# A change to a kernel

A Trainium2 kernel in raw Bass. Each change is traced through the code before it is run; then its result is given, and at the end why.

## The inputs

From the reference program:

~~~python
kernel_name = 'mk_xattn_seq_d1_seqx_r4_30b351'
~~~

The reference program's inputs, by name, type and shape:

~~~text
x: float32 [128, 128, 320]
ctx_2048: float32 [128, 128, 512]
L0_xattn_to_q_w: float32 [320, 320]
L0_xattn_to_k_w: float32 [512, 320]
L0_xattn_to_v_w: float32 [512, 320]
L0_xattn_to_k_object_w: float32 [512, 320]
L0_xattn_to_v_object_w: float32 [512, 320]
L0_xattn_to_k_others_w: float32 [512, 320]
L0_xattn_to_v_others_w: float32 [512, 320]
L0_xattn_to_k_ip_w: float32 [512, 320]
L0_xattn_to_v_ip_w: float32 [512, 320]
L0_xattn_to_out_w: float32 [320, 320]
L0_xattn_to_out_b: float32 [320]
~~~

## The kernel

This version passes the check below. Parts that the changes do not touch are left out, as marked.

~~~python
import concourse.bass as bass
from concourse import mybir
from contextlib import ExitStack
B, S, T = 128, 128, 128
C, CA = 320, 512
H = 20
D = C // H
SEGS = [(0, 77), (77, 81), (81, 85), (85, 128)]
NSEG = len(SEGS)
SCALE = 1.0 / float(D) ** 0.5
P = 128
NB = 4
G = B // NB
RG = 32
NRG = P // RG
UH = 16
UNITS = [(0, 0), (1, 0), (2, None), (0, 1), (1, 1)]
NU = len(UNITS)
PT_OF = [0, 1, 2, 0, 1]
QH = 4
NCH = UH // QH
VW = 2 * D
CK = CA // P
CX = 3
MKV = 2 * C // P
MK = 3
CT = C - 2 * P
SMALL = [1, 2]
LARGE = [0, 3]
W0 = SEGS[0][1] + SEGS[0][1] % 2
SA, SE = SEGS[SMALL[0]][0], SEGS[SMALL[-1]][1]
NSM = SE - SA
N_SMALL = len(SMALL) * MKV
N_CONSTS = 2
N_PADS = 3
FIRST = [("q", 0), ("q", 1), ("q", 2), ("kv", 0), ("kv", 1), ("kv", 2)]
SEQ = [("kv", 3), ("kv", 4), ("q", 0), ("v", 0), ("v", 1), ("q", 1), ("kv", 0), ("v", 2), ("v", 3), ("q", 2),
       ("kv", 1), ("kv", 2)]
LAST = [job for job in SEQ if job not in FIRST]
RING = [("tr", 0, 0), ("tr", 0, 1), ("tr", 0, 2), ("y", 0, 0), ("tr", 0, 3),
# ... lines 41 to 44 left out
LAST_SLOTS = 5
def live(i, n):
    return not isinstance(i, int) or 0 <= i < n
def job_count(g, job):
    body = g - 1 if job in FIRST else g
    if isinstance(body, int) and body == -1:
        return FIRST.index(job) + 1
    order = LAST if isinstance(body, int) and body == G - 1 else SEQ
    return body * len(SEQ) + len(FIRST) + order.index(job) + 1
def bank_of(g, job):
    if isinstance(g, int) and (g == 0 and job in FIRST or g == G - 1 and job in LAST):
        return (FIRST if job in FIRST else LAST).index(job) % 2
    return SEQ.index(job) % 2
def unit_of(g, n):
    return (g + n // NU, n % NU) if n >= 0 else (g - 1, n + NU)
def place_of(s, h):
    m, j, ab = h // 8, h % 8 // 2, h % 2
    if m < 2:
        return PT_OF[m + 3 * (s // 2)], 4 * j + 2 * (s % 2) + ab
    return PT_OF[2], 4 * (j + 2 * (s // 2)) + 2 * (s % 2) + ab
def xattn_kernel(nc: bass.Bass, x, xT, cT, cT_small, wq, wk, wv, wko, wvo, wkt, wvt, wki, wvi, wo, bo, out):
    fp32 = mybir.dt.float32
    fp32r = mybir.dt.float32r
    ALU = mybir.AluOpType
    ACT = mybir.ActivationFunctionType
    AX = mybir.AxisListType
    small_scr = nc.dram_tensor("small_scratch", [G, P, MKV * NB * NSM], fp32, kind="Internal").ap()
    with ExitStack() as stack:
        def sb(name, shape, dt=fp32):
            return stack.enter_context(nc.sbuf_tensor(name, shape, dt))
        def banks(name, n=1):
            return stack.enter_context(nc.psum_tensor(name, [P, n * 512], fp32))
        def sem(name):
            return stack.enter_context(nc.semaphore(name))
        x_raw = sb("x_raw", [P, CX, NB * S])
        x_hi = sb("x_hi", [P, CX, NB * S], fp32r)
        x_lo = sb("x_lo", [P, CX, NB * S], fp32r)
        c_in = sb("c_in", [P, CK, NB, T])
        c0 = [sb(f"c0_{i}", [P, CK, NB, W0], fp32r) for i in range(2)]
        x_res = sb("x_res", [P, 2, C])
        vT = sb("vT", [P, 3, NB, T])
        w_q2 = sb("w_q2", [P, 3, CT])
        w3 = sb("w3", [P, CK, 2 * C])
        w0 = [sb(f"w0_{i}", [P, CK, 2 * C], fp32r) for i in range(2)]
        w_q = [sb(f"w_q{i}", [P, 3, 2 * P], fp32r) for i in range(2)]
        w_o = [sb(f"w_o{i}", [P, 3, C], fp32r) for i in range(2)]
        small = sb("small", [P, MKV, NB, NSM])
        c_few = sb("c_few", [P, CK, NB * B])
        ident = sb("ident", [P, P])
        parity = sb("parity", [P, 2])
        q_T = [sb("q_T0", [P, NB * S]), sb("q_T1", [P, NB * S]), sb("q_T2", [P, NB // 2 * S])]
        k_T = [sb("k_T0", [P, 2, NB, T]), sb("k_T1", [P, 2, NB, T]), sb("k_T2", [P, 2, NB // 2, T])]
        m_seg = sb("m_seg", [P, UH, NSEG])
        probs = sb("probs", [P, NU * UH, T])
        pT = sb("pT", [P, 3 * UH, S])
        v_new = sb("v_new", [P, NB, C])
        v_pad = sb("v_pad", [P, NB, H, VW])
        l_seg = sb("l_seg", [P, UH, NSEG])
        rl = sb("rl", [P, NU, UH, NSEG])
        oT_raw = sb("oT_raw", [P, 2, 3, S])
        oT = [sb(f"oT{i}", [P, 2, 3, S], fp32r) for i in range(2)]
        y_all = sb("y_all", [P, 3 * C])
        y = y_all[:, 0:2 * C].rearrange("p (i c) -> p i c", i=2)
        probs_flat = probs[:, :, :].rearrange("p h t -> p (h t)")
        at_small = 2 * UH * T
        n_small = len(SMALL) * CK * 2 * C
        w_small = probs_flat[:, at_small:at_small + n_small].rearrange("p (s k c) -> p s k c", s=len(SMALL), k=CK)
        few_a = probs_flat[:, at_small + n_small:at_small + n_small + 2 * NB * B].rearrange("p (k n) -> p k n", k=2)
        few_b = vT[:, 1:3, :, :].rearrange("p k b t -> p k (b t)")
        small_all = pT[:, :, :].rearrange("p h s -> p (h s)")[:, 0:G * MKV * NB * NSM]\
            .rearrange("p (g m b t) -> p g m b t", g=G, m=MKV, b=NB)
        wq_raw = v_new[:, 0:3, :]
        wo_raw = y_all[:, 0:3 * C].rearrange("p (k c) -> p k c", k=3)
        v_flat = v_pad[:, :, :, :].rearrange("p b h w -> p (b h w)")
        w0_raw = v_flat.rearrange("p (k c) -> p k c", k=CK)
        s_ps = banks("s_ps", NRG)
        s_rows = s_ps[:, :].rearrange("p (j s a t) -> p j s a t", j=NRG, s=2, a=2)
        s_heads = s_ps[:, :].rearrange("p (h t) -> p h t", h=UH)
        job_ps = [banks(f"job_ps{i}") for i in range(2)]
        ring_ps = [banks(f"ring_ps{i}") for i in range(2)]
        w_q_loaded = sem("w_q_loaded")
        w_q2_loaded = sem("w_q2_loaded")
        w_q2_padded = sem("w_q2_padded")
        w_kv_loaded = [sem(f"w_kv_loaded{i}") for i in range(2)]
        w_o_loaded = sem("w_o_loaded")
        c_few_loaded = sem("c_few_loaded")
        w_few_loaded = [sem(f"w_few_loaded{i}") for i in range(2)]
        consts_made = sem("consts_made")
        pads_made = sem("pads_made")
        ident_made = sem("ident_made")
        parity_made = sem("parity_made")
        v_pad_cleared = sem("v_pad_cleared")
        x_loaded = sem("x_loaded")
        c_loaded = sem("c_loaded")
        x_hi_made = sem("x_hi_made")
        x_lo_made = sem("x_lo_made")
        w_hi_made = sem("w_hi_made")
        w_lo_made = sem("w_lo_made")
        w0_hi_made = sem("w0_hi_made")
        w0_lo_made = sem("w0_lo_made")
        c_hi_made = sem("c_hi_made")
        c_lo_made = sem("c_lo_made")
        small_filled = sem("small_filled")
        small_freed = sem("small_freed")
        small_stored = sem("small_stored")
        small_rest_stored = sem("small_rest_stored")
        small_loaded = sem("small_loaded")
        job_filled = sem("job_filled")
        job_emptied = sem("job_emptied")
        v_spread = sem("v_spread")
        res_loaded = [sem(f"res_loaded{i}") for i in range(2)]
        s_filled = sem("s_filled")
        max_reduced = sem("max_reduced")
        shifted = sem("shifted")
        exp_done = sem("exp_done")
        l_made = sem("l_made")
        rl_made = sem("rl_made")
        scaled = sem("scaled")
        tr_filled = sem("tr_filled")
        tr_copied = sem("tr_copied")
        pv_filled = sem("pv_filled")
# ... lines 166 to 173 left out
        block = stack.enter_context(nc.Block())
        def after(eng, s, value):
            if not isinstance(value, int) or value > 0:
                eng.wait_ge(s, value)
        def groups(eng, slot, begun=0):
            def body(g, at=0):
                for n in range(at, NU):
                    slot(g, n)
            body(0, begun)
            with eng.Fori(1, G - 3) as g:
                body(g)
            for g in range(G - 3, G):
                body(g)
            for n in range(LAST_SLOTS):
                slot(G, n)
        seg_w = [(wk, wv), (wko, wvo), (wkt, wvt), (wki, wvi)]
        N_W_Q = 3
        W_FIRST = [(wq_raw[:, 0:2, 0:2 * P], w_q[0][:, 0:2, :]), (wq_raw[P - CT:P, 2, 0:2 * P], w_q[0][P - CT:P, 2, :]),
                   (wq_raw[0:CT, 2, 0:2 * P], w_q[1][0:CT, 2, :])]
        W_SECOND = [(wq_raw[:, 0:2, 0:2 * P], w_q[0][:, 0:2, :], w_q[1][:, 0:2, :]),
                    (wq_raw[0:CT, 2, 0:2 * P], w_q[1][0:CT, 2, :], w_q[0][0:CT, 2, :])]
        @block.sync
        def _(sp):
            def load_c(g):
                if not (isinstance(g, int) and g == 0):
                    sp.wait_ge(job_filled, job_count(g - 1, ("kv", MKV - 1)))
                sp.dma_start(c_in[:, :, :, :].rearrange("p k b t -> p k (b t)"), cT[g]).then_inc(c_loaded, 16)
            def load_small(g):
                if isinstance(g, int) and g == 1:
                    sp.wait_ge(small_stored, 16)
                elif isinstance(g, int) and g == 2:
                    sp.wait_ge(small_rest_stored, 16)
                sp.dma_start(small[:, :, :, :].rearrange("p m b t -> p (m b t)"), small_scr[g]).then_inc(small_loaded, 16)
            def load_x(g):
                if not (isinstance(g, int) and g == 0):
                    sp.wait_ge(job_filled, job_count(g - 1, ("q", 2)))
                sp.dma_start(x_raw[:, :, :], xT[g]).then_inc(x_loaded, 16)
            def load_res(b, i):
                sp.dma_start(x_res[:, i, :], x[b]).then_inc(res_loaded[i], 16)
            def finish(g, s):
                b = g * NB + s
                if live(b, B):
                    sp.wait_ge(y_made, b + 1)
                    sp.dma_start(out[b], y[:, s % 2, :]).then_inc(y_stored[s % 2], 16)
                    if live(b + 2, B):
                        load_res(b + 2, s % 2)
            def load_w(dst, s, which, loaded):
                sp.dma_start(dst[:, :, which * C:(which + 1) * C],
                             seg_w[s][which].rearrange("(k p) c -> p k c", p=P)).then_inc(loaded, 16)
            sp.dma_start(wq_raw[:, 0:2, :], wq[0:2 * P, :].rearrange("(k p) c -> p k c", p=P)).then_inc(w_q_loaded, 16)
            for at in (0, P - CT):
                sp.dma_start(wq_raw[at:at + CT, 2, :], wq[2 * P:C, :]).then_inc(w_q_loaded, 16)
            load_x(0)
            sp.dma_start(w_q2[:, 0:2, :], wq[0:2 * P, 2 * P:C].rearrange("(k p) c -> p k c", p=P)).then_inc(w_q2_loaded, 16)
            sp.dma_start(w_q2[0:CT, 2, :], wq[2 * P:C, 2 * P:C]).then_inc(w_q2_loaded, 16)
            sp.dma_start(c_few[:, :, :], cT_small[0]).then_inc(c_few_loaded, 16)
            for i in range(len(SMALL)):
                load_w(w_small[:, i, :, :], SMALL[i], 0, w_few_loaded[0])
            sp.dma_start(few_a, cT_small[1][:, 0:2, :]).then_inc(c_few_loaded, 16)
            sp.dma_start(few_b, cT_small[1][:, 2:4, :]).then_inc(c_few_loaded, 16)
            load_c(0)
            for s in LARGE:
                load_w(w0_raw if s == 0 else w3, s, 0, w_kv_loaded[0])
            for i in range(len(SMALL)):
                load_w(w_small[:, i, :, :], SMALL[i], 1, w_few_loaded[1])
            for s in LARGE:
                load_w(w0_raw if s == 0 else w3, s, 1, w_kv_loaded[1])
            load_x(1)
            sp.dma_start(wo_raw[:, 0:2, :], wo[0:2 * P, :].rearrange("(k p) c -> p k c", p=P)).then_inc(w_o_loaded, 16)
            sp.dma_start(wo_raw[0:CT, 2, :], wo[2 * P:C, :]).then_inc(w_o_loaded, 16)
            sp.wait_ge(pads_made, N_PADS)
            sp.dma_start(wo_raw[CT:CT + 1, 2, :], bo.rearrange("(a c) -> a c", a=1)).then_inc(w_o_loaded, 16)
            for i in range(2):
                load_res(i, i)
            sp.wait_ge(small_freed, N_SMALL)
            sp.dma_start(small_scr[1], small_all[:, 1, :, :, :].rearrange("p m b t -> p (m b t)")).then_inc(small_stored, 16)
            sp.dma_start(small_scr[2:G].rearrange("g p n -> p g n"),
                         small_all[:, 2:G, :, :, :].rearrange("p g m b t -> p g (m b t)")).then_inc(small_rest_stored, 16)
            def body(g):
                if live(g + 1, G):
                    load_c(g + 1)
                    load_small(g + 1)
                for s in range(3):
                    finish(g - 1, s)
                if live(g + 2, G):
                    load_x(g + 2)
                finish(g - 1, 3)
            body(0)
            with sp.Fori(1, G - 3) as g:
                body(g)
            for g in range(G - 3, G):
                body(g)
            for s in range(NB):
                finish(G - 1, s)
            for i in range(2):
                sp.wait_ge(y_stored[i], 16 * B // 2)
        @block.gpsimd
        def _(pool):
            pool.memset(ident[:, :], 0.0).then_inc(consts_made, 1)
            pool.memset(vT[0:P - CT, 0, :, :], 0.0).then_inc(consts_made, 1)
            pool.wait_ge(consts_made, N_CONSTS)
            pool.affine_select(out=ident[:, :], in_=ident[:, :], compare_op=ALU.not_equal, fill=1.0, base=0,
                               pattern=[[-1, P]], channel_multiplier=1).then_inc(ident_made, 1)
            def c_low(g, i):
                pool.wait_ge(c_hi_made, (g - 1) * 2 + i + 1)
                a = 2 * i
                pool.tensor_tensor(c0[1][:, a:a + 2, :, :].rearrange("p k b t -> p (k b) t"),
                                   c_in[:, a:a + 2, :, 0:W0].rearrange("p k b t -> p (k b) t"),
                                   c0[0][:, a:a + 2, :, :].bitcast(fp32).rearrange("p k b t -> p (k b) t"), ALU.subtract)\
                    .then_inc(c_lo_made, 1)
            def x_low(g, k):
                pool.wait_ge(x_hi_made, (g - 1) * CX + k + 1)
                pool.tensor_tensor(x_lo[:, k, :], x_raw[:, k, :], x_hi[:, k, :].bitcast(fp32), ALU.subtract)\
                    .then_inc(x_lo_made, 1)
            def scale(g, u):
                n = g * NU + u
                pool.wait_ge(rl_made, n + 1)
                pr = probs[:, u * UH:(u + 1) * UH, :]
                r = rl[:, u, :, :]
                for s in LARGE:
                    a, e = SEGS[s]
                    pool.tensor_tensor(pr[:, :, a:e], pr[:, :, a:e], r[:, :, s:s + 1].broadcast_to((P, UH, e - a)), ALU.mult)
                v = pr[:, :, SA:SE].rearrange("p h (a t) -> p h a t", a=len(SMALL))
                rs = r[:, :, SMALL[0]:SMALL[-1] + 1].rearrange("p h (a t) -> p h a t", t=1)
                pool.tensor_tensor(v, v, rs.broadcast_to((P, UH, len(SMALL), NSM // len(SMALL))), ALU.mult)\
                    .then_inc(scaled, 1)
            def oT_low(g, s):
                b = g * NB + s
                pool.wait_ge(oT_hi_made, b + 1)
                pool.tensor_tensor(oT[1][:, s % 2, :, :], oT_raw[:, s % 2, :, :], oT[0][:, s % 2, :, :].bitcast(fp32),
                                   ALU.subtract).then_inc(oT_lo_made, 1)
            for n, (raw, first, second) in enumerate(W_SECOND):
                pool.wait_ge(w_hi_made, len(W_FIRST))
                after(pool, w_lo_made, n)
                pool.tensor_tensor(second, raw, first.bitcast(fp32), ALU.subtract).then_inc(w_lo_made, 1)
            for k in range(CX):
                x_low(1, k)
            for m in range(MKV):
                pool.wait_ge(w0_hi_made, m + 1)
                pool.tensor_tensor(w0[1][:, :, m * P:(m + 1) * P], w0_raw[:, :, m * P:(m + 1) * P],
                                   w0[0][:, :, m * P:(m + 1) * P].bitcast(fp32), ALU.subtract).then_inc(w0_lo_made, 1)
            pool.wait_ge(wo_hi_made, 1)
            pool.tensor_tensor(w_o[1][:, :, :], wo_raw[:, :, :], w_o[0][:, :, :].bitcast(fp32), ALU.subtract)\
                .then_inc(wo_lo_made, 1)
            def slot(g, n):
                if live(g, G):
                    scale(g, n)
                if n == 0:
                    if live(g - 1, G):
                        oT_low(g - 1, 1)
                    if live(g + 1, G) and not (isinstance(g, int) and g == 0):
                        x_low(g + 1, 1)
                        x_low(g + 1, 2)
                if n == 1:
                    if isinstance(g, int) and g == 0:
                        pool.wait_ge(job_filled, job_count(0, ("kv", MKV - 1)))
                        pool.wait_ge(w0_lo_made, MKV)
                        pool.memset(v_flat, 0.0).then_inc(v_pad_cleared, 1)
                    if live(g + 1, G):
                        c_low(g + 1, 0)
                        c_low(g + 1, 1)
                if n == 2 and live(g - 1, G):
                    oT_low(g - 1, 2)
                    oT_low(g - 1, 3)
                if n == 4:
                    if live(g, G):
                        oT_low(g, 0)
                    if live(g + 2, G):
                        x_low(g + 2, 0)
            groups(pool, slot)
        @block.scalar
        def _(act):
            def evacuate(g, job):
                kind, i = job
                ps = job_ps[bank_of(g, job)]
                tokens = ps[:, :].rearrange("p (b t) -> p b t", b=NB)
                act.wait_ge(job_filled, job_count(g, job))
                if kind == "v":
                    after(act, v_spread, (g - 1) * NB + i + 1)
                    act.activation(v_new[:, i, :], ps[:, P - CT:3 * P], ACT.Copy).then_inc(job_emptied, 1)
                elif kind == "q":
                    after(act, s_filled, (g - 1) * NU + (4, 5, 3)[i])
                    act.activation(q_T[i][:, :], ps[:, 0:(NB * S, NB * S, NB // 2 * S)[i]], ACT.Copy).then_inc(job_emptied, 1)
                elif i < 2:
                    after(act, s_filled, (g - 1) * NU + (4, 5)[i])
                    act.activation(k_T[i][:, 0, :, :], tokens, ACT.Copy, scale=parity[:, 0:1])
                    act.activation(k_T[i][:, 1, :, :], tokens, ACT.Copy, scale=parity[:, 1:2]).then_inc(job_emptied, 1)
                elif i == 2:
                    after(act, s_filled, (g - 1) * NU + 3)
                    for a in range(2):
                        for half in range(2):
                            at = half * CT
                            act.activation(k_T[2][at:at + CT, a, :, :], tokens[0:CT, 2 * half:2 * half + 2, :], ACT.Copy,
                                           scale=parity[0:CT, a:a + 1])
                    act.activation(vT[CT:P, 0, :, :], tokens[CT:P, :, :], ACT.Copy).then_inc(job_emptied, 1)
                else:
                    act.activation(vT[:, i - 2, :, :], tokens, ACT.Copy).then_inc(job_emptied, 1)
            def c_high(g, i):
                act.wait_ge(c_loaded, (g + 1) * 16)
                act.activation(c0[0][:, 2 * i:2 * i + 2, :, :], c_in[:, 2 * i:2 * i + 2, :, 0:W0], ACT.Copy).then_inc(c_hi_made, 1)
            def x_high(g, k):
                if k == 0:
                    act.wait_ge(x_loaded, (g + 1) * 16)
                    if not (isinstance(g, int) and g == 1):
                        act.wait_ge(job_filled, job_count(g - 1, ("q", 1)))
                act.activation(x_hi[:, k, :], x_raw[:, k, :], ACT.Copy).then_inc(x_hi_made, 1)
            def exponent(g, u):
                act.wait_ge(shifted, g * NU + u + 1)
                pr = probs[:, u * UH:(u + 1) * UH, :]
                act.activation(pr, pr, ACT.Exp, scale=SCALE).then_inc(exp_done, 1)
            def copy_pT(g, n, q):
                gg, u = unit_of(g, n - 1)
                if not live(gg, G):
                    return
                act.wait_ge(tr_filled, NCH * (gg * NU + u) + q + 1)
                if q == 0:
                    if isinstance(gg, int) and (gg, u) == (0, 0):
                        act.wait_ge(small_stored, 16)
                        act.wait_ge(small_rest_stored, 16)
                    after(act, pv_filled, gg * NB + (0 if u < 3 else 2))
                h = PT_OF[u] * UH + q * QH
                ring = ring_ps[RING.index(("tr", n, q)) % 2]
                act.activation(pT[:, h:h + QH, :], ring[:, :].rearrange("p (h s) -> p h s", h=QH), ACT.Copy)\
                   .then_inc(tr_copied, 1)
            def copy_oT(g, n, s):
                b = g * NB + s
                ring = ring_ps[RING.index(("pv", n, s)) % 2]
                act.wait_ge(pv_filled, b + 1)
                after(act, oT_lo_made, b - 1)
                act.activation(oT_raw[:, s % 2, 0:2, :], ring[:, 0:2 * S].rearrange("p (k s) -> p k s", k=2), ACT.Copy)
                act.activation(oT_raw[0:CT, s % 2, 2, :], ring[0:CT, 2 * S:3 * S], ACT.Copy).then_inc(oT_copied, 1)
            def oT_high(g, s):
                b = g * NB + s
                act.wait_ge(oT_copied, b + 1)
                after(act, y_filled, b - 1)
                act.activation(oT[0][:, s % 2, :, :], oT_raw[:, s % 2, :, :], ACT.Copy).then_inc(oT_hi_made, 1)
            def spread(g, i):
                act.wait_ge(job_emptied, job_count(g, ("v", i)))
                if isinstance(g, int) and (g, i) == (0, 0):
                    act.wait_ge(v_pad_cleared, 1)
                after(act, pv_filled, (g - 1) * NB + i + 1)
                dst = v_pad[:, i, :, :].rearrange("p (a e) (f d) -> p a (e f) d", e=2, f=2)
                act.activation(dst[:, :, 0:4:3, :], v_new[:, i, :].rearrange("p (a e d) -> p a e d", e=2, d=D), ACT.Copy)\
                   .then_inc(v_spread, 1)
            act.wait_ge(w_q_loaded, 16 * N_W_Q)
            for raw, first in W_FIRST:
                act.activation(first, raw, ACT.Copy).then_inc(w_hi_made, 1)
            act.wait_ge(w_lo_made, len(W_SECOND))
            act.wait_ge(consts_made, N_CONSTS)
            act.wait_ge(pads_made, N_PADS)
            act.wait_ge(parity_made, 2)
            for i in range(3):
                evacuate(0, ("q", i))
            for k in range(CX):
                x_high(1, k)
            evacuate(0, ("kv", 0))
            exponent(0, 0)
            for i in range(2):
                act.wait_ge(w_kv_loaded[i], 16 * 2)
            for m in range(MKV):
                act.activation(w0[0][:, :, m * P:(m + 1) * P], w0_raw[:, :, m * P:(m + 1) * P], ACT.Copy)\
                   .then_inc(w0_hi_made, 1)
            evacuate(0, ("kv", 1))
            evacuate(0, ("kv", 2))
            act.wait_ge(w_o_loaded, 16 * 3)
            act.activation(w_o[0][:, :, :], wo_raw[:, :, :], ACT.Copy).then_inc(wo_hi_made, 1)
            def slot(g, n):
                nxt, u = unit_of(g, n + 1)
# ... lines 442 to 473 left out
                if n == 2:
                    if live(g - 1, G):
                        oT_high(g - 1, 2)
                        oT_high(g - 1, 3)
                    if live(g + 1, G):
                        evacuate(g + 1, ("q", 1))
                    copy_pT(g, n, 0)
                    if live(g, G):
                        spread(g, 0)
                    copy_pT(g, n, 1)
                    if live(g, G):
                        spread(g, 1)
                    if live(g + 1, G):
                        evacuate(g + 1, ("kv", 0))
                    copy_pT(g, n, 2)
                    if live(g, G):
                        evacuate(g, ("v", 2))
                    copy_pT(g, n, 3)
                    if live(g, G):
                        evacuate(g, ("v", 3))
                if n == 3:
                    if live(g + 1, G):
                        evacuate(g + 1, ("q", 2))
                    copy_pT(g, n, 0)
                    if live(g, G):
                        spread(g, 2)
                        spread(g, 3)
                    if live(g + 1, G):
                        evacuate(g + 1, ("kv", 1))
                    copy_pT(g, n, 1)
                    copy_pT(g, n, 2)
                    copy_pT(g, n, 3)
                if n == 4:
                    if live(g + 1, G):
                        evacuate(g + 1, ("kv", 2))
                    if live(g, G):
                        copy_oT(g, n, 0)
# ... lines 511 to 523 left out
        def _(dve):
            def reduce_max(g, u):
                dve.wait_ge(s_filled, g * NU + u + 1)
                for k in LARGE:
                    a, e = SEGS[k]
                    dve.tensor_reduce(m_seg[:, :, k:k + 1], s_heads[:, :, a:e], axis=AX.X, op=ALU.max).then_inc(max_reduced, 1)
                dve.tensor_reduce(m_seg[:, :, SMALL[0]:SMALL[-1] + 1],
                                  s_heads[:, :, SA:SE].rearrange("p h (a t) -> p h a t", a=len(SMALL)),
                                  axis=AX.X, op=ALU.max).then_inc(max_reduced, 1)
# ... lines 533 to 547 left out
            def sum_up(g, u):
                n = g * NU + u
                pr = probs[:, u * UH:(u + 1) * UH, :]
                dve.wait_ge(exp_done, n + 1)
                after(dve, rl_made, n)
                for s in LARGE:
                    a, e = SEGS[s]
                    dve.tensor_reduce(l_seg[:, :, s:s + 1], pr[:, :, a:e], axis=AX.X, op=ALU.add)
                dve.tensor_reduce(l_seg[:, :, SMALL[0]:SMALL[-1] + 1],
                                  pr[:, :, SA:SE].rearrange("p h (a t) -> p h a t", a=len(SMALL)),
                                  axis=AX.X, op=ALU.add).then_inc(l_made, 1)
            def invert(g, u):
                n = g * NU + u
                dve.wait_ge(l_made, n + 1)
                after(dve, scaled, n - NU + 1)
                dve.reciprocal(rl[:, u, :, :], l_seg[:, :, :]).then_inc(rl_made, 1)
            def add_residual(g, s):
                b = g * NB + s
                ring = ring_ps[RING.index(("y", s, s)) % 2]
                dve.wait_ge(y_filled, b + 1)
                dve.wait_ge(res_loaded[s % 2], (g * (NB // 2) + s // 2 + 1) * 16)
                if isinstance(g, int) and g == 0 and s < 2:
                    dve.wait_ge(wo_lo_made, 1)
                after(dve, y_stored[s % 2], (g * (NB // 2) + s // 2) * 16)
                dve.tensor_tensor(y[:, s % 2, :], ring[:, 0:C], x_res[:, s % 2, :], ALU.add).then_inc(y_made, 1)
            dve.memset(w_q2[CT:P, 2, :], 0.0).then_inc(w_q2_padded, 1)
            dve.memset(wo_raw[CT:P, 2, :], 0.0).then_inc(pads_made, 1)
            dve.memset(oT_raw[CT:P, :, 2, :], 0.0).then_inc(pads_made, 1)
            dve.wait_ge(pads_made, N_PADS - 1)
            dve.memset(oT_raw[CT:CT + 1, :, 2, :], 1.0).then_inc(pads_made, 1)
            dve.wait_ge(ident_made, 1)
            heads = ident[:, :].rearrange("p (r a d) -> p a r d", a=2, d=D)
            for a in range(2):
                dve.tensor_reduce(parity[:, a:a + 1], heads[:, a, :, :], axis=AX.XY, op=ALU.add).then_inc(parity_made, 1)
            def copy_small(m):
                for i in range(len(SMALL)):
                    n = len(SMALL) * m + i
                    dve.wait_ge(small_filled, n + 1)
                    k = SEGS[SMALL[i]][0] - SA
                    dve.tensor_copy(small_all[:, :, m, :, k:k + NB].rearrange("p g b t -> p t g b"),
                                    ring_ps[n % 2][:, :].rearrange("p (t g b) -> p t g b", t=NB, g=G)).then_inc(small_freed, 1)
            def slot(g, n):
                nxt, u = unit_of(g, n + 1)
                if live(nxt, G):
                    reduce_max(nxt, u)
                    shift(nxt, u)
                if live(g, G):
                    sum_up(g, n)
                    invert(g, n)
                if n > 0 and live(g - 1, G):
                    add_residual(g - 1, n - 1)
# ... lines 599 to 604 left out
            copy_small(3)
            copy_small(4)
            groups(dve, slot, 1)
        @block.tensor
        def _(pe):
            def small_jobs(m):
                pe.wait_ge(c_few_loaded, 16 * 3)
                pe.wait_ge(w_few_loaded[0], 16 * len(SMALL))
                if m >= 2:
                    pe.wait_ge(w_few_loaded[1], 16 * len(SMALL))
                for i in range(len(SMALL)):
                    n = len(SMALL) * m + i
                    after(pe, small_freed, n - 1)
                    for k in range(CK):
                        few = c_few[:, k, :] if i == 0 else few_a[:, k, :] if k < 2 else few_b[:, k - 2, :]
                        last = pe.matmul(ring_ps[n % 2][:, :], w_small[:, i, k, m * P:(m + 1) * P], few,
                                         start=(k == 0), stop=(k == CK - 1))
                    last.then_inc(small_filled, 1)
            def wait_bank(g, job):
                after(pe, job_emptied, job_count(g, job) - 2)
            def context_last(g, i):
                job = ("kv", i)
                wait_bank(g, job)
                dst = job_ps[bank_of(g, job)][:, :].rearrange("p (b t) -> p b t", b=NB)
                if i == 0:
                    pe.wait_ge(c_loaded, (g + 1) * 16)
                if isinstance(g, int) and g == 0:
                    pe.wait_ge(w_kv_loaded[0], 16 * 2)
                    if i >= 2:
                        pe.wait_ge(w_kv_loaded[1], 16 * 2)
                a, e = SEGS[3]
                for k in range(CK):
                    pe.matmul(dst[:, :, a:e], w3[:, k, i * P:(i + 1) * P], c_in[:, k, :, a:e], start=(k == 0),
                              stop=(k == CK - 1))
            def context_first(g, i):
                job = ("kv", i)
                dst = job_ps[bank_of(g, job)][:, :].rearrange("p (b t) -> p b t", b=NB)
                m = slice(i * P, (i + 1) * P)
                if isinstance(g, int) and g == 0:
                    a, e = SEGS[0]
                    for k in range(CK):
                        pe.matmul(dst[:, :, a:e], w0_raw[:, k, m], c_in[:, k, :, a:e], start=(k == 0), stop=(k == CK - 1))
                    pe.wait_ge(small_freed, len(SMALL) * (i + 1))
                    few = small_all[:, 0, i, :, :]
                else:
                    if i == 0:
                        pe.wait_ge(c_lo_made, g * 2)
                        if isinstance(g, int) and g == 1:
                            pe.wait_ge(w0_lo_made, MKV)
                        pe.wait_ge(small_loaded, g * 16)
                    for k in range(CK):
                        for a, c in ((0, 0), (0, 1), (1, 0)):
                            pe.matmul(dst[:, :, 0:W0], w0[a][:, k, m], c0[c][:, k, :, :],
                                      start=(k == 0 and (a, c) == (0, 0)), stop=(k == CK - 1 and (a, c) == (1, 0)))
                    few = small[:, i, :, :]
                pe.matmul(dst[:, :, SA:SE], ident[:, :], few, start=True, stop=True).then_inc(job_filled, 1)
            def query(g, i):
                job = ("q", i)
                wait_bank(g, job)
                ps = job_ps[bank_of(g, job)]
                if i == 2:
                    if isinstance(g, int) and g == 0:
                        pe.wait_ge(w_q2_loaded, 16 * 2)
                        pe.wait_ge(w_q2_padded, 1)
                    w = NB * S // 2
                    for k in range(3):
                        for half in range(2):
                            last = pe.matmul(ps[half * CT:(half + 1) * CT, 0:w], w_q2[:, k, :],
                                             x_raw[:, k, half * w:(half + 1) * w], start=(k == 0), stop=(k == 2))
                elif isinstance(g, int) and g == 0:
                    for k in range(3):
                        rows = P if k < 2 else CT
                        last = pe.matmul(ps[:, :], wq_raw[0:rows, k, i * P:(i + 1) * P], x_raw[0:rows, k, :],
                                         start=(k == 0), stop=(k == 2))
                else:
                    if i == 0:
                        if isinstance(g, int) and g == 1:
                            pe.wait_ge(w_lo_made, len(W_SECOND))
                        pe.wait_ge(x_lo_made, g * CX)
                    for k in range(2):
                        for a, c in ((0, 0), (0, 1), (1, 0)):
                            pe.matmul(ps[:, :], w_q[a][:, k, i * P:(i + 1) * P], (x_hi, x_lo)[c][:, k, :],
                                      start=(k == 0 and (a, c) == (0, 0)), stop=False)
                    for c in range(2):
                        last = pe.matmul(ps[:, :], w_q[0][:, 2, i * P:(i + 1) * P], (x_hi, x_lo)[c][:, 2, :],
                                         start=False, stop=(c == 1))
                last.then_inc(job_filled, 1)
            def turn_values(g, i):
                job = ("v", i)
                wait_bank(g, job)
                ps = job_ps[bank_of(g, job)]
                if i == 0:
                    pe.wait_ge(job_emptied, job_count(g, ("kv", MKV - 1)))
                for k in range(3):
                    last = pe.transpose(ps[:, k * P:(k + 1) * P], vT[:, k, i, :], ident[:, :])
                last.then_inc(job_filled, 1)
            def scores(g, u):
                m, pair = UNITS[u]
                if u < 3:
                    pe.wait_ge(job_emptied, job_count(g, ("kv", m)))
                after(pe, shifted, g * NU + u)
                for s in range(2):
                    b = s if pair is None else 2 * pair + s
                    for j in range(NRG):
                        rows = slice(j * RG, (j + 1) * RG)
                        last = pe.matmul(s_rows[:, j, s, :, :], q_T[m][rows, b * S:(b + 1) * S], k_T[m][rows, :, b, :],
                                         start=True, stop=True)
                last.then_inc(s_filled, 1)
            def wait_ring(g, at):
                while True:
                    at -= 2
                    if at < 0:
                        at, g = at + len(RING), g - 1
                    if isinstance(g, int) and g < 0:
                        return
                    kind, n, i = RING[at]
                    if kind == "tr":
                        gg, u = unit_of(g, n - 1)
                        if live(gg, G):
                            pe.wait_ge(tr_copied, NCH * (gg * NU + u) + i + 1)
                            return
                    gg = g if (kind, n) == ("pv", 4) else g - 1
                    if kind == "pv" and live(gg, G):
                        pe.wait_ge(oT_copied, gg * NB + i + 1)
                        return
                    if kind == "y" and live(gg, G):
                        pe.wait_ge(y_made, gg * NB + i + 1)
                        return
            def transpose_p(g, n, q):
                gg, u = unit_of(g, n - 1)
                if not live(gg, G):
                    return
                at = RING.index(("tr", n, q))
                wait_ring(g, at)
                pe.wait_ge(scaled, gg * NU + u + 1)
                for k in range(QH):
                    last = pe.transpose(ring_ps[at % 2][:, k * S:(k + 1) * S], probs[:, u * UH + q * QH + k, :], ident[:, :])
                last.then_inc(tr_filled, 1)
            def values(g, n, s):
                gg = g if n == 4 else g - 1
                if not live(gg, G):
                    return
                at = RING.index(("pv", n, s))
                wait_ring(g, at)
                pe.wait_ge(v_spread, gg * NB + s + 1)
                pe.wait_ge(tr_copied, NCH * (gg * NU + (3 if s < 2 else 5)))
                for k in range(3):
                    for e in range(2):
                        for a in range(4 if k < 2 else 2):
                            h = 8 * k + 2 * a + e
                            buf, i = place_of(s, h)
                            last = pe.matmul(ring_ps[at % 2][a * VW:(a + 1) * VW, k * S:(k + 1) * S], v_pad[:, s, h, :],
                                             pT[:, buf * UH + i, :], start=(e == 0), stop=(e == 1))
                last.then_inc(pv_filled, 1)
            def project(g, s):
                if not live(g - 1, G):
                    return
                at = RING.index(("y", s, s))
                wait_ring(g, at)
                if isinstance(g, int) and (g, s) == (1, 0):
                    pe.wait_ge(wo_lo_made, 1)
                pe.wait_ge(oT_lo_made, (g - 1) * NB + s + 1)
                for k in range(3):
                    for a, c in ((0, 0), (0, 1), (1, 0)):
                        last = pe.matmul(ring_ps[at % 2][:, 0:C], oT[a][:, s % 2, k, :], w_o[c][:, k, :],
                                         start=(k == 0 and (a, c) == (0, 0)), stop=(k == 2 and (a, c) == (1, 0)))
                last.then_inc(y_filled, 1)
            pe.wait_ge(w_q_loaded, 16 * N_W_Q)
            pe.wait_ge(x_loaded, 16)
            for i in range(3):
                query(0, i)
            pe.wait_ge(ident_made, 1)
            small_jobs(0)
            context_last(0, 0)
            context_first(0, 0)
            scores(0, 0)
            small_jobs(1)
            context_last(0, 1)
            context_first(0, 1)
# ... lines 784 to 861 left out
_X = "L0_xattn_"
_INS = ["x", "xT", "cT", "cT_small"] + [_X + n for n in (
    "to_q_w", "to_k_w", "to_v_w", "to_k_object_w", "to_v_object_w", "to_k_others_w", "to_v_others_w",
    "to_k_ip_w", "to_v_ip_w", "to_out_w", "to_out_b")]
def kernel(**inputs):
# ... lines 867 to 881 left out
    for name in _INS:
        a = _np.ascontiguousarray(laid_out[name])
        arrays[f"in_{name}"] = a
        args.append(nc.dram_tensor(f"in_{name}", a.shape, _mybir.dt.from_np(a.dtype), kind="ExternalInput").ap())
    args.append(nc.dram_tensor("out_0", (B, S, C), _mybir.dt.float32, kind="ExternalOutput").ap())
# ... lines 887 to 890 left out
~~~

## The check

Each version is built for the chip and then run in the instruction-level simulator with its race detector on. The run must end, and the outputs must be finite and agree with the reference within bounds. A version can fail by a data race, a semaphore race, a deadlock, NaN or inf, wrong values, a read of memory that it has not written, or a refusal by the build. The simulator fills memory that was never written with NaN and refuses most reads of bytes that still belong to an earlier tile.

## Change 1, to the kernel above

~~~diff
--- before.py
+++ after.py
@@ -89,15 +89,16 @@
         w_q = [sb(f"w_q{i}", [P, 3, 2 * P], fp32r) for i in range(2)]
         w_o = [sb(f"w_o{i}", [P, 3, C], fp32r) for i in range(2)]
         small = sb("small", [P, MKV, NB, NSM])
-        c_few = sb("c_few", [P, CK, NB * B])
+        c_few = sb("c_few", [P, CK - 1, NB * B])
         ident = sb("ident", [P, P])
+        ident_r = sb("ident_r", [P, P], fp32r)
         parity = sb("parity", [P, 2])
         q_T = [sb("q_T0", [P, NB * S]), sb("q_T1", [P, NB * S]), sb("q_T2", [P, NB // 2 * S])]
         k_T = [sb("k_T0", [P, 2, NB, T]), sb("k_T1", [P, 2, NB, T]), sb("k_T2", [P, 2, NB // 2, T])]
         m_seg = sb("m_seg", [P, UH, NSEG])
         probs = sb("probs", [P, NU * UH, T])
+        probs_r = sb("probs_r", [P, UH, T], fp32r)
         pT = sb("pT", [P, 3 * UH, S])
-        v_new = sb("v_new", [P, NB, C])
         v_pad = sb("v_pad", [P, NB, H, VW])
         l_seg = sb("l_seg", [P, UH, NSEG])
         rl = sb("rl", [P, NU, UH, NSEG])
@@ -110,10 +111,12 @@
         n_small = len(SMALL) * CK * 2 * C
         w_small = probs_flat[:, at_small:at_small + n_small].rearrange("p (s k c) -> p s k c", s=len(SMALL), k=CK)
         few_a = probs_flat[:, at_small + n_small:at_small + n_small + 2 * NB * B].rearrange("p (k n) -> p k n", k=2)
+        few_last = x_res[:, :, :].rearrange("p i c -> p (i c)")[:, 0:NB * B]
         few_b = vT[:, 1:3, :, :].rearrange("p k b t -> p k (b t)")
         small_all = pT[:, :, :].rearrange("p h s -> p (h s)")[:, 0:G * MKV * NB * NSM]\
             .rearrange("p (g m b t) -> p g m b t", g=G, m=MKV, b=NB)
-        wq_raw = v_new[:, 0:3, :]
+        wq_raw = pT[:, :, :].rearrange("p h s -> p (h s)")[:, G * MKV * NB * NSM:G * MKV * NB * NSM + 3 * C]\
+            .rearrange("p (k c) -> p k c", k=3)
         wo_raw = y_all[:, 0:3 * C].rearrange("p (k c) -> p k c", k=3)
         v_flat = v_pad[:, :, :, :].rearrange("p b h w -> p (b h w)")
         w0_raw = v_flat.rearrange("p (k c) -> p k c", k=CK)
@@ -132,6 +135,7 @@
         consts_made = sem("consts_made")
         pads_made = sem("pads_made")
         ident_made = sem("ident_made")
+        ident_r_made = sem("ident_r_made")
         parity_made = sem("parity_made")
         v_pad_cleared = sem("v_pad_cleared")
         x_loaded = sem("x_loaded")
@@ -151,7 +155,7 @@
         small_loaded = sem("small_loaded")
         job_filled = sem("job_filled")
         job_emptied = sem("job_emptied")
-        v_spread = sem("v_spread")
+        moved = [sem(f"moved{i}") for i in range(2)]
         res_loaded = [sem(f"res_loaded{i}") for i in range(2)]
         s_filled = sem("s_filled")
         max_reduced = sem("max_reduced")
@@ -226,7 +230,8 @@
             load_x(0)
             sp.dma_start(w_q2[:, 0:2, :], wq[0:2 * P, 2 * P:C].rearrange("(k p) c -> p k c", p=P)).then_inc(w_q2_loaded, 16)
             sp.dma_start(w_q2[0:CT, 2, :], wq[2 * P:C, 2 * P:C]).then_inc(w_q2_loaded, 16)
-            sp.dma_start(c_few[:, :, :], cT_small[0]).then_inc(c_few_loaded, 16)
+            sp.dma_start(c_few[:, :, :], cT_small[0][:, 0:CK - 1, :]).then_inc(c_few_loaded, 16)
+            sp.dma_start(few_last, cT_small[0][:, CK - 1, :]).then_inc(c_few_loaded, 16)
             for i in range(len(SMALL)):
                 load_w(w_small[:, i, :, :], SMALL[i], 0, w_few_loaded[0])
             sp.dma_start(few_a, cT_small[1][:, 0:2, :]).then_inc(c_few_loaded, 16)
@@ -243,26 +248,48 @@
             sp.dma_start(wo_raw[0:CT, 2, :], wo[2 * P:C, :]).then_inc(w_o_loaded, 16)
             sp.wait_ge(pads_made, N_PADS)
             sp.dma_start(wo_raw[CT:CT + 1, 2, :], bo.rearrange("(a c) -> a c", a=1)).then_inc(w_o_loaded, 16)
+            sp.wait_ge(small_freed, N_SMALL)
             for i in range(2):
                 load_res(i, i)
-            sp.wait_ge(small_freed, N_SMALL)
             sp.dma_start(small_scr[1], small_all[:, 1, :, :, :].rearrange("p m b t -> p (m b t)")).then_inc(small_stored, 16)
             sp.dma_start(small_scr[2:G].rearrange("g p n -> p g n"),
                          small_all[:, 2:G, :, :, :].rearrange("p g m b t -> p g (m b t)")).then_inc(small_rest_stored, 16)
+            def move(g, u, half):
+                n = g * NU + u
+                at = half * UH // 2
+                if half == 0:
+                    sp.wait_ge(scaled, n + 1)
+                after(sp, tr_filled, NCH * (n - 1) + NCH // 2 * (half + 1))
+                sp.dma_start(probs_r[:, at:at + UH // 2, :].bitcast(fp32), probs[:, u * UH + at:u * UH + at + UH // 2, :])\
+                  .then_inc(moved[half], 16)
             def body(g):
+                if not (isinstance(g, int) and g == 0):
+                    move(g - 1, 4, 0)
+                    move(g - 1, 4, 1)
                 if live(g + 1, G):
                     load_c(g + 1)
                     load_small(g + 1)
-                for s in range(3):
-                    finish(g - 1, s)
+                move(g, 0, 0)
+                move(g, 0, 1)
+                finish(g - 1, 0)
+                move(g, 1, 0)
+                move(g, 1, 1)
+                finish(g - 1, 1)
+                move(g, 2, 0)
+                move(g, 2, 1)
+                finish(g - 1, 2)
                 if live(g + 2, G):
                     load_x(g + 2)
+                move(g, 3, 0)
                 finish(g - 1, 3)
+                move(g, 3, 1)
             body(0)
             with sp.Fori(1, G - 3) as g:
                 body(g)
             for g in range(G - 3, G):
                 body(g)
+            for half in range(2):
+                move(G - 1, 4, half)
             for s in range(NB):
                 finish(G - 1, s)
             for i in range(2):
@@ -316,6 +343,10 @@
             pool.tensor_tensor(w_o[1][:, :, :], wo_raw[:, :, :], w_o[0][:, :, :].bitcast(fp32), ALU.subtract)\
                 .then_inc(wo_lo_made, 1)
             def slot(g, n):
+                if isinstance(g, int) and (g, n) == (0, 1):
+                    pool.wait_ge(job_filled, job_count(0, ("kv", MKV - 1)))
+                    pool.wait_ge(w0_lo_made, MKV)
+                    pool.memset(v_flat, 0.0).then_inc(v_pad_cleared, 1)
                 if live(g, G):
                     scale(g, n)
                 if n == 0:
@@ -325,10 +356,6 @@
                         x_low(g + 1, 1)
                         x_low(g + 1, 2)
                 if n == 1:
-                    if isinstance(g, int) and g == 0:
-                        pool.wait_ge(job_filled, job_count(0, ("kv", MKV - 1)))
-                        pool.wait_ge(w0_lo_made, MKV)
-                        pool.memset(v_flat, 0.0).then_inc(v_pad_cleared, 1)
                     if live(g + 1, G):
                         c_low(g + 1, 0)
                         c_low(g + 1, 1)
@@ -349,8 +376,12 @@
                 tokens = ps[:, :].rearrange("p (b t) -> p b t", b=NB)
                 act.wait_ge(job_filled, job_count(g, job))
                 if kind == "v":
-                    after(act, v_spread, (g - 1) * NB + i + 1)
-                    act.activation(v_new[:, i, :], ps[:, P - CT:3 * P], ACT.Copy).then_inc(job_emptied, 1)
+                    if isinstance(g, int) and (g, i) == (0, 0):
+                        act.wait_ge(v_pad_cleared, 1)
+                    after(act, pv_filled, (g - 1) * NB + i + 1)
+                    dst = v_pad[:, i, :, :].rearrange("p (a e) (f d) -> p a (e f) d", e=2, f=2)
+                    act.activation(dst[:, :, 0:4:3, :], ps[:, P - CT:3 * P].rearrange("p (a e d) -> p a e d", e=2, d=D),
+                                   ACT.Copy).then_inc(job_emptied, 1)
                 elif kind == "q":
                     after(act, s_filled, (g - 1) * NU + (4, 5, 3)[i])
                     act.activation(q_T[i][:, :], ps[:, 0:(NB * S, NB * S, NB // 2 * S)[i]], ACT.Copy).then_inc(job_emptied, 1)
@@ -407,14 +438,6 @@
                 act.wait_ge(oT_copied, b + 1)
                 after(act, y_filled, b - 1)
                 act.activation(oT[0][:, s % 2, :, :], oT_raw[:, s % 2, :, :], ACT.Copy).then_inc(oT_hi_made, 1)
-            def spread(g, i):
-                act.wait_ge(job_emptied, job_count(g, ("v", i)))
-                if isinstance(g, int) and (g, i) == (0, 0):
-                    act.wait_ge(v_pad_cleared, 1)
-                after(act, pv_filled, (g - 1) * NB + i + 1)
-                dst = v_pad[:, i, :, :].rearrange("p (a e) (f d) -> p a (e f) d", e=2, f=2)
-                act.activation(dst[:, :, 0:4:3, :], v_new[:, i, :].rearrange("p (a e d) -> p a e d", e=2, d=D), ACT.Copy)\
-                   .then_inc(v_spread, 1)
             act.wait_ge(w_q_loaded, 16 * N_W_Q)
             for raw, first in W_FIRST:
                 act.activation(first, raw, ACT.Copy).then_inc(w_hi_made, 1)
@@ -422,6 +445,7 @@
             act.wait_ge(consts_made, N_CONSTS)
             act.wait_ge(pads_made, N_PADS)
             act.wait_ge(parity_made, 2)
+            act.activation(ident_r[:, :], ident[:, :], ACT.Copy).then_inc(ident_r_made, 1)
             for i in range(3):
                 evacuate(0, ("q", i))
             for k in range(CX):
@@ -478,11 +502,7 @@
                     if live(g + 1, G):
                         evacuate(g + 1, ("q", 1))
                     copy_pT(g, n, 0)
-                    if live(g, G):
-                        spread(g, 0)
                     copy_pT(g, n, 1)
-                    if live(g, G):
-                        spread(g, 1)
                     if live(g + 1, G):
                         evacuate(g + 1, ("kv", 0))
                     copy_pT(g, n, 2)
@@ -495,9 +515,6 @@
                     if live(g + 1, G):
                         evacuate(g + 1, ("q", 2))
                     copy_pT(g, n, 0)
-                    if live(g, G):
-                        spread(g, 2)
-                        spread(g, 3)
                     if live(g + 1, G):
                         evacuate(g + 1, ("kv", 1))
                     copy_pT(g, n, 1)
@@ -608,7 +625,7 @@
         @block.tensor
         def _(pe):
             def small_jobs(m):
-                pe.wait_ge(c_few_loaded, 16 * 3)
+                pe.wait_ge(c_few_loaded, 16 * 4)
                 pe.wait_ge(w_few_loaded[0], 16 * len(SMALL))
                 if m >= 2:
                     pe.wait_ge(w_few_loaded[1], 16 * len(SMALL))
@@ -616,7 +633,7 @@
                     n = len(SMALL) * m + i
                     after(pe, small_freed, n - 1)
                     for k in range(CK):
-                        few = c_few[:, k, :] if i == 0 else few_a[:, k, :] if k < 2 else few_b[:, k - 2, :]
+                        few = (c_few[:, k, :] if k < CK - 1 else few_last) if i == 0 else few_a[:, k, :] if k < 2 else few_b[:, k - 2, :]
                         last = pe.matmul(ring_ps[n % 2][:, :], w_small[:, i, k, m * P:(m + 1) * P], few,
                                          start=(k == 0), stop=(k == CK - 1))
                     last.then_inc(small_filled, 1)
@@ -736,9 +753,10 @@
                     return
                 at = RING.index(("tr", n, q))
                 wait_ring(g, at)
-                pe.wait_ge(scaled, gg * NU + u + 1)
+                pe.wait_ge(moved[q // 2], (gg * NU + u + 1) * 16)
                 for k in range(QH):
-                    last = pe.transpose(ring_ps[at % 2][:, k * S:(k + 1) * S], probs[:, u * UH + q * QH + k, :], ident[:, :])
+                    last = pe.transpose(ring_ps[at % 2][:, k * S:(k + 1) * S].bitcast(fp32r), probs_r[:, q * QH + k, :],
+                                        ident_r[:, :])
                 last.then_inc(tr_filled, 1)
             def values(g, n, s):
                 gg = g if n == 4 else g - 1
@@ -746,7 +764,7 @@
                     return
                 at = RING.index(("pv", n, s))
                 wait_ring(g, at)
-                pe.wait_ge(v_spread, gg * NB + s + 1)
+                pe.wait_ge(job_emptied, job_count(gg, ("v", s)))
                 pe.wait_ge(tr_copied, NCH * (gg * NU + (3 if s < 2 else 5)))
                 for k in range(3):
                     for e in range(2):
@@ -774,6 +792,7 @@
             for i in range(3):
                 query(0, i)
             pe.wait_ge(ident_made, 1)
+            pe.wait_ge(ident_r_made, 1)
             small_jobs(0)
             context_last(0, 0)
             context_first(0, 0)
~~~

### Trace

1. Hunks in order.
 - `c_few` shrinks to 3 chunks; `ident_r` and `probs_r` (fp32r) are added; `v_new` goes.
 - `few_last` aliases `x_res`; `wq_raw` moves into `pT`.
 - Semaphores: `ident_r_made` and `moved[0..1]` are added, `v_spread` removed.
 - SP: a fourth small-context load; `load_res` goes after `small_freed`; `move` copies `probs` to `probs_r` in halves, among the `finish` calls.
 - Pool: the `v_flat` memset goes before `scale(0, 1)`.
 - ACT: `evacuate` of "v" writes `v_pad` directly; `spread` goes; `ident_r` is made.
 - PE: `c_few_loaded` becomes 64, `few_last` is read, transposes take fp32r, and `values` waits on `job_emptied`.

2. Space, in bytes per partition.
 - Before: x_raw/hi/lo 18432, c_in 8192, c0 9984, x_res 2560, vT 6144, w_q2 768, w3 10240, w0 20480, w_q 6144, w_o 7680, small 640, c_few 8192, ident 512, parity 8, q_T 5120, k_T 10240, m_seg 256, probs 40960, pT 24576, v_new 5120, v_pad 10240, l_seg 256, rl 1280, oT_raw 3072, oT 6144, y_all 3840. Total 211080.
 - Change: −2048 + 512 + 8192 − 5120 = +1536, giving 212616.
 - The Trainium skill's SBUF page puts the usable size at 224 − 16, about 208 KiB. That leaves about 200 bytes, and padding `parity` to 32 costs 24. It fits.

3. `few_last` takes elements 0..511 of 640 in `x_res`. Can `load_res` overwrite it early? `sp.wait_ge(small_freed, N_SMALL)` now precedes both loads. Count 10 means DVE copied job 9, after all ten small jobs on PE. The load itself is counted: four DMAs, and PE waits for 64. Nothing `small_jobs` needs sits behind that SP wait.

4. `wq_raw` in `pT`: `small_all` ends at 32·5·4·8 = 5120, and `wq_raw` covers 5120..6079 of 6144, so the two are disjoint. Unit 2's `copy_pT` writes 4096..6143 later. The old readers are `query(0, i)`, ACT's `W_FIRST` and Pool's `W_SECOND`. ACT has waited on `w_lo_made` and on `job_filled` for q0 to q2 before any `copy_pT`. Closed.

5. `ident_r` is written by ACT after `parity_made` 2. DVE raised that after `ident_made`, so the source exists. PE waits for `ident_r_made` after `query(0, 2)`. ACT makes it before its q evacuations, needing only Pool and DVE setup plus the weight splits. No cycle.

6. Fp32r operands. `move` writes `probs_r[...].bitcast(fp32)` from fp32 `probs`, so there is no DMA cast; the DMA page ties casts to GpSimd, and this DMA is on SP. The transpose has fp32r data, an fp32r identity and an fp32r view of PSUM. The PSUM page says transposes write the input dtype uncast, and 4 bytes suits PSUM. Columns are 128 each, four per 2 KiB bank. Whether the builder demands a rounded producer for fp32r data is something the Trainium skill does not say; this is a residual risk. Even if values were rounded, only the small fp32r error would enter.

7. `moved` counts, with n = 5g + u.
 - n = 0: half 0 waits `scaled` 1; the `tr_filled` thresholds −2 and 0 are skipped. PE waits for 16.
 - n = 1: half 0 waits `tr_filled` 2 (chunks 0, 1 of unit 0, heads 0..7), half 1 waits 4.
 - n = 7: thresholds 26 and 28; PE waits for 128.
 - n = 159: thresholds 634 and 636, issued after the loops.
 Could two DMAs share one semaphore in flight? The next half-0 DMA needs `tr_filled` 4(n−1)+2, and PE raised that only after `moved[0]` reached 16n. The previous DMA has landed. Half 1 is alike.

8. Reuse of `probs` by the next group's `shift`: those lines are left out. Any wait that ordered the rewrite after the old transposes still covers the DMA, because chunk 0 now follows `moved[0]` and chunk 2 follows `moved[1]`. Pool's writes precede through `scaled`, and half 1 is issued behind half 0's wait.

9. Direct write of `v_pad`. For g = 0 ACT waits `v_pad_cleared` at i = 0; later i follow in ACT's queue. For later g it waits `pv_filled` ≥ 4(g−1)+i+1. Are those PV jobs late? `copy_pT` for unit 3 needs `pv_filled` 4g+2, and unit 0 of the next group needs all four, so the PV jobs of g−1 precede the unit-0 copies in slot 1. v2 and v3 are evacuated in slot 2; v0 and v1 need only the two PV jobs of slot 4. `values` waits `job_emptied` at the exact v job, with `LAST` numbering for group 31. The copy's shapes are both [P, 10, 2, 16].

10. Pool's earlier memset waits kv4 of group 0 and `w0_lo_made` 5. The latter is Pool's own finished work. kv4 needs the banks emptied and `copy_small(4)`; neither needs `scale(0, 1)`. ACT's hi copies of `w0_raw` precede through `w0_hi_made`. This placement prevents ACT, waiting in v0, from depending on `scale(0, 1)`.

11. SP ordering as a deadlock question. Body g begins with `move(g-1, 4, *)`, feeding slot 0. `load_c(g+1)` waits kv4 of g, the second job of `SEQ`; then come the moves for unit 0. PE's slot body is left out, but kv4 comes ahead of q0, v0 and v1, while q1 is evacuated in slot 2, so kv4 is an early-slot job. `load_x(g+2)` waits q2 of g+1, a slot 3 job, and unit 2's moves already precede it.

12. `finish(g-1, 3)` sits between the halves of unit 3. Its `y_made` comes from DVE slot 4, behind `reduce_max(g+1, 0)`, hence behind PE's `scores(g+1, 0)`. Could that follow chunk 2 of unit 3, which needs `move(g, 3, 1)`? `wait_ring` makes the job two places after `("y", 3, 3)` wait for that `y_made`. With y in slot 3, that job is at latest the second of slot 4, ahead of `("tr", 4, 2)`. The version before could run only if the scores came earlier still. The other `finish` calls follow both halves of the unit transposed in the DVE slot they await. This suspicion closes on the ring order, partly unprinted.

13. End: body(31) leaves unit 4, moved after the loops for PE's slot (32, 0); then come the `finish` calls. ACT no longer waits on `v_spread`, and the printed code keeps no user of it or of `v_new`.

14. Weighing: no failure follows from the printed lines. The riskiest new access is the DMA into `probs_r`, closed against its readers by `after(sp, tr_filled, ...)` and PE's `pe.wait_ge(moved[q // 2], ...)`. Residual risks, in order: a build refusal over unrounded fp32r data or the margin of about 200 bytes, then a cycle through unseen PE order. The forecast is a pass.

Verdict before the run: it passes the check (chance of passing: 70 in 100).

### Result

The version passed the check. It also gave the right result on a Trainium2 chip.

## Why change 1 passed

A near version read memory that it had not written, or went out of bounds:

~~~text
RuntimeError: Attempt to read data for sbuf tensor ident_bits_50 (id: 26) accessed memory that's potentially conflicting with
  - ident (line 74, 
~~~

From that version to this one (the hunks that bear on the fault; 15 others are left out):

~~~diff
--- before.py
+++ after.py
@@ -73,7 +73,4 @@
         def sb(name, shape, dt=fp32):
             return stack.enter_context(nc.sbuf_tensor(name, shape, dt))
-        def sb_and_bits(name, shape):
-            at = -(-nc.sbuf_base // 32) * 32
-            return sb(name, shape), nc.alloc_sbuf_tensor_at(name + "_bits", shape, fp32r, offset=at)
         def banks(name, n=1):
             return stack.enter_context(nc.psum_tensor(name, [P, n * 512], fp32))
@@ -86,5 +83,5 @@
         c0 = [sb(f"c0_{i}", [P, CK, NB, W0], fp32r) for i in range(2)]
         x_res = sb("x_res", [P, 2, C])
-        vT, vT_bits = sb_and_bits("vT", [P, 3, NB, T])
+        vT = sb("vT", [P, 3, NB, T])
         w_q2 = sb("w_q2", [P, 3, CT])
         w3 = sb("w3", [P, CK, 2 * C])
@@ -93,13 +90,14 @@
         w_o = [sb(f"w_o{i}", [P, 3, C], fp32r) for i in range(2)]
         small = sb("small", [P, MKV, NB, NSM])
-        c_few = sb("c_few", [P, CK, NB * B])
-        ident, ident_bits = sb_and_bits("ident", [P, P])
+        c_few = sb("c_few", [P, CK - 1, NB * B])
+        ident = sb("ident", [P, P])
+        ident_r = sb("ident_r", [P, P], fp32r)
         parity = sb("parity", [P, 2])
         q_T = [sb("q_T0", [P, NB * S]), sb("q_T1", [P, NB * S]), sb("q_T2", [P, NB // 2 * S])]
         k_T = [sb("k_T0", [P, 2, NB, T]), sb("k_T1", [P, 2, NB, T]), sb("k_T2", [P, 2, NB // 2, T])]
         m_seg = sb("m_seg", [P, UH, NSEG])
-        probs, probs_bits = sb_and_bits("probs", [P, NU * UH, T])
+        probs = sb("probs", [P, NU * UH, T])
+        probs_r = sb("probs_r", [P, UH, T], fp32r)
         pT = sb("pT", [P, 3 * UH, S])
-        v_new = sb("v_new", [P, NB, C])
         v_pad = sb("v_pad", [P, NB, H, VW])
         l_seg = sb("l_seg", [P, UH, NSEG])
@@ -247,19 +249,39 @@
             sp.wait_ge(pads_made, N_PADS)
             sp.dma_start(wo_raw[CT:CT + 1, 2, :], bo.rearrange("(a c) -> a c", a=1)).then_inc(w_o_loaded, 16)
+            sp.wait_ge(small_freed, N_SMALL)
             for i in range(2):
                 load_res(i, i)
-            sp.wait_ge(small_freed, N_SMALL)
             sp.dma_start(small_scr[1], small_all[:, 1, :, :, :].rearrange("p m b t -> p (m b t)")).then_inc(small_stored, 16)
             sp.dma_start(small_scr[2:G].rearrange("g p n -> p g n"),
                          small_all[:, 2:G, :, :, :].rearrange("p g m b t -> p g (m b t)")).then_inc(small_rest_stored, 16)
+            def move(g, u, half):
+                n = g * NU + u
+                at = half * UH // 2
+                if half == 0:
+                    sp.wait_ge(scaled, n + 1)
+                after(sp, tr_filled, NCH * (n - 1) + NCH // 2 * (half + 1))
+                sp.dma_start(probs_r[:, at:at + UH // 2, :].bitcast(fp32), probs[:, u * UH + at:u * UH + at + UH // 2, :])\
+                  .then_inc(moved[half], 16)
             def body(g):
+                if not (isinstance(g, int) and g == 0):
+                    move(g - 1, 4, 0)
+                    move(g - 1, 4, 1)
                 if live(g + 1, G):
                     load_c(g + 1)
                     load_small(g + 1)
-                for s in range(3):
-                    finish(g - 1, s)
+                move(g, 0, 0)
+                move(g, 0, 1)
+                finish(g - 1, 0)
+                move(g, 1, 0)
+                move(g, 1, 1)
+                finish(g - 1, 1)
+                move(g, 2, 0)
+                move(g, 2, 1)
+                finish(g - 1, 2)
                 if live(g + 2, G):
                     load_x(g + 2)
+                move(g, 3, 0)
                 finish(g - 1, 3)
+                move(g, 3, 1)
             body(0)
             with sp.Fori(1, G - 3) as g:
@@ -482,9 +503,5 @@
                         evacuate(g + 1, ("q", 1))
                     copy_pT(g, n, 0)
-                    if live(g, G):
-                        spread(g, 0)
                     copy_pT(g, n, 1)
-                    if live(g, G):
-                        spread(g, 1)
                     if live(g + 1, G):
                         evacuate(g + 1, ("kv", 0))
@@ -740,8 +754,8 @@
                 at = RING.index(("tr", n, q))
                 wait_ring(g, at)
-                pe.wait_ge(scaled, gg * NU + u + 1)
+                pe.wait_ge(moved[q // 2], (gg * NU + u + 1) * 16)
                 for k in range(QH):
-                    last = pe.transpose(ring_ps[at % 2][:, k * S:(k + 1) * S].bitcast(fp32r),
-                                        probs_bits[:, u * UH + q * QH + k, :], ident_bits[:, :])
+                    last = pe.transpose(ring_ps[at % 2][:, k * S:(k + 1) * S].bitcast(fp32r), probs_r[:, q * QH + k, :],
+                                        ident_r[:, :])
                 last.then_inc(tr_filled, 1)
             def values(g, n, s):
@@ -751,5 +765,5 @@
                 at = RING.index(("pv", n, s))
                 wait_ring(g, at)
-                pe.wait_ge(v_spread, gg * NB + s + 1)
+                pe.wait_ge(job_emptied, job_count(gg, ("v", s)))
                 pe.wait_ge(tr_copied, NCH * (gg * NU + (3 if s < 2 else 5)))
                 for k in range(3):
~~~

The change could most easily break where PE gets its fp32r data. The near version declared `ident_bits`, `probs_bits` and `vT_bits` with `nc.alloc_sbuf_tensor_at(name + "_bits", shape, fp32r, offset=at)`, over the bytes of `ident`, `probs` and `vT`. The writers named the fp32 tensors; the transposes read the other names. Its message says the read of `ident_bits_50` conflicts with `ident`: bytes are owned by the tensor under whose name they were written. That rule comes from the message and the stated check, not from a skill page.

This version gives the fp32r operands storage of their own. `act.activation(ident_r[:, :], ident[:, :], ACT.Copy)` fills `ident_r`, and `pe.wait_ge(ident_r_made, 1)` precedes its first read. `move` fills `probs_r` through `probs_r[...].bitcast(fp32)`, a view of the same tensor, so writer and reader share a name. `turn_values` reads plain `vT` and `ident`, as in the kernel above.

The single copy of `probs_r` is then kept right by `after(sp, tr_filled, NCH * (n - 1) + NCH // 2 * (half + 1))` against overwriting, and by `pe.wait_ge(moved[q // 2], (gg * NU + u + 1) * 16)` against early reading. The DMA page's rule of one semaphore per in-flight slot is met by two semaphores, each with one DMA outstanding.

The trace in hindsight. The forecast was right. Steps 5 to 7 decided it: a written `ident_r`, a legal `move`, and the `tr_filled` and `moved` thresholds, which recount correctly. Step 2's sum recounts to 212616 of about 212,800 bytes. Steps 8, 11 and 12 rested on left-out lines: `shift`, PE's slot body and most of `RING`; step 12's "The version before could run only if the scores came earlier still" is inference. The run settles those doubts as to races and deadlock, and settles the build doubts of steps 6 and 14: the space fits and the fp32r operands were accepted. The chip run also gave right values.

To carry over. When a kernel needs a second dtype for operands in SBUF, check that the bytes are written under the tensor that is read: a filled copy, as here, not a second allocation laid over the first. For a single copy buffer, recount both the wait that frees it and the wait that publishes it.
